# A change to a kernel

A Trainium2 kernel in raw Bass. Each change is traced through the code before it is run; then its result is given, and at the end why.

## The inputs

From the reference program:

~~~python
kernel_name = 'mk_macaron_d1_jaxref_r8_881c6b'
~~~

The reference program's inputs, by name, type and shape:

~~~text
L0_attn_x: float32 [8, 256, 128]
L0_attn_Wq: float32 [128, 1024]
L0_attn_Wk: float32 [128, 256]
L0_attn_Wv: float32 [128, 256]
L0_attn_Wo: float32 [1024, 128]
L0_ffn_router_w: float32 [128, 64]
L0_ffn_gate_w: float32 [64, 128, 64]
L0_ffn_up_w: float32 [64, 128, 64]
L0_ffn_down_w: float32 [64, 64, 128]
L0_ffn_shared_gate_w: float32 [128, 64]
L0_ffn_shared_up_w: float32 [128, 64]
L0_ffn_shared_down_w: float32 [64, 128]
~~~

## The kernel

This version passes the check below. Parts that the changes do not touch are left out, as marked.

~~~python
import concourse.bass as bass
from concourse import mybir
from contextlib import ExitStack
def macaron_block(nc, x_in, wq_in, wkv_in, wo_in, router_in, gu_in, down_in, sg_in, su_in, sd_in, const_in, out):
    f32 = mybir.dt.float32
    bf16 = mybir.dt.bfloat16
    u32 = mybir.dt.uint32
    i32 = mybir.dt.int32
    ALU = mybir.AluOpType
    ACT = mybir.ActivationFunctionType
    AX = mybir.AxisListType.X
    P = 128
    B, T, C = x_in.shape
    TILES = B * T // P
    TPB = T // P
    H, G, D = 16, 4, 64
    E, I, K, CAP = 64, 64, 8, 64
    NG, TOPG = 8, 4
    EG = E // NG
    PAIRS = E // 2
    CH = E * TILES // P
    EC = P // TILES
    ROW = C + E
    EPS, NEG = 1e-5, -1e30
    ctx = ExitStack()
    with ctx:
        def sb(name, shape, dt=f32):
            return ctx.enter_context(nc.sbuf_tensor(name, shape, dt))
        def sem(name):
            return ctx.enter_context(nc.semaphore(name))
        NCONST = const_in.shape[1]
        const = sb("const", [P, NCONST])
        at = [0]
        def piece(n):
            at[0] += n
            return const[:, at[0] - n:at[0]]
        ident = piece(P)
        tri_f, before_f, own_f = piece(P), piece(P), piece(EC)
        tile_start, ones_col, slot_half = piece(1), piece(1), piece(1)
        iota = piece(P)
        causal = piece(2 * P)
        rope_q = piece(T)
        cos_k = piece(TPB * 32).rearrange("p (j r) -> p j r", j=TPB)
        sin_k = piece(TPB * 32).rearrange("p (j r) -> p j r", j=TPB)
        nsin_k = piece(TPB * 32).rearrange("p (j r) -> p j r", j=TPB)
        assert at[0] == NCONST
        tri = sb("tri", [P, P], bf16)
        before = sb("before", [P, P], bf16)
        own = sb("own", [P, EC], bf16)
        ext = sb("ext", [P, CH, 3], bf16)
        iota_b = sb("iota_b", [P, P], bf16)
        wq = sb("wq", [P, H, P])
        wkv = sb("wkv", [P, 2 * G * D])
        wo = sb("wo", [P, H * D // P, C])
        w_router = sb("w_router", [P, E])
        w_gu = sb("w_gu", [P, E, 2 * I])
        w_down = sb("w_down", [P, PAIRS, C])
        w_sg = sb("w_sg", [P, I])
# ... lines 59 to 74 left out
        qT = bufA[:, 0:H * T].rearrange("p (h t) -> p h t", t=T)
# ... lines 76 to 105 left out
        y_left = bufC[:, 2 * 4 * C:4 * 4 * C].rearrange("p (k n) -> p k n", k=2)
        far = sb("far", [P, 1])
        far1 = sb("far1", [1, 1])
        far_i = sb("far_i", [1, 1], i32)
        y_sum = sb("y_sum", [P, 2, C])
        xb = sb("xb", [P, T])
        kvn = hT[:, :, :]
        assert 2 * G * D == 4 * P and TPB == 2
        cut = [0]
        def attn(n):
            cut[0] += n
            return bufB[:, cut[0] - n:cut[0]]
        yT = attn(H // 2 * T).rearrange("p (j t) -> p j t", t=T)
        pT = attn(4 * 3 * P).rearrange("p (k t) -> p k t", t=3 * P)
        sm = attn(2 * 3 * P).rearrange("p (k t) -> p k t", t=3 * P)
        kd = attn(TPB * G * 2 * D).rearrange("p (j g a d) -> p j g a d", j=TPB, g=G, a=2)
# ... lines 122 to 124 left out
        kt1 = bufC[:, n1:n2].rearrange("p (g a r) -> p g a r", g=G, a=2)
        n3 = n2 + G * D
        kt2 = bufC[:, n2:n3].rearrange("p (g a r) -> p g a r", g=G, a=2)
# ... lines 128 to 131 left out
        bank = [ctx.enter_context(nc.psum_tensor(f"bank{i}", [P, 512], f32)) for i in range(8)]
        table = nc.dram_tensor("gather_table", [TILES * P, ROW], f32, kind="Internal").ap()
# ... lines 134 to 191 left out
        s_kvn = sem("kv_next")
        s_v = sem("v")
        s_kpart = sem("k_rope_parts")
        s_rinv = sem("row_sum_inverse")
        s_kr = sem("k_rope")
        s_ktr = sem("kT_psum")
        s_kt = sem("kT")
        s_qp = sem("q_psum")
        s_qr = sem("q_rope")
        s_qk = sem("scores_psum")
        s_max = sem("row_max")
        s_exp = sem("exp")
        s_nrm = sem("normalised")
        s_tr = sem("pT_psum")
        s_pt = sem("pT")
# ... lines 207 to 211 left out
        def wait(eng, s, count):
            if not isinstance(count, int) or count > 0:
                eng.wait_ge(s, count)
        SHARED_BANK = (0, 2, 1, 3)
        LN_TILES = ([range(TILES)], [range(4 * g, 4 * g + 4) for g in range(4)], [range(12), range(12, TILES)])
        PARTS_BEFORE = (0, 1, 5)
        LN_BANK = (0, 4, 0)
        HB = H // 2
        Q_AT = {1: (1, 2), 2: (2, 3), 4: (3, 2), 5: (4, 3), 7: (5, 3), 9: (6, 3), 11: (7, 2)}
        KV_AT, Q0_AT, KT_AT = (6, 8), 12, (13, 14)
        Q_BANK = {p: n for p, n in Q_AT.values()} | {0: 3}
        block = ctx.enter_context(nc.Block())
        @block.sync
        def _(sp):
            x_tiles = x_in.rearrange("b (j p) c -> p (b j) c", p=P)
            for g in range(4):
                sp.dma_start(x[:, 4 * g:4 * g + 4, :], x_tiles[:, 4 * g:4 * g + 4, :]).then_inc(s_x[g], 16)
            sp.dma_start(w_router[:, :], router_in).then_inc(s_wr, 16)
            sp.dma_start(w_sg[:, :], sg_in).then_inc(s_ws, 16)
            sp.dma_start(w_su[:, :], su_in).then_inc(s_ws, 16)
            sp.dma_start(w_sd[0:I, :], sd_in).then_inc(s_ws, 16)
            sp.dma_start(w_sd[I:P, :], sd_in).then_inc(s_ws, 16)
            sp.dma_start(w_gu[:, :, :], gu_in).then_inc(s_wgu, 16)
            sp.dma_start(w_down[:, :, :], down_in).then_inc(s_wd, 16)
            sp.dma_start(wq[:, :, :], wq_in).then_inc(s_wa, 16)
            sp.dma_start(wkv[:, :], wkv_in).then_inc(s_wa, 16)
            sp.dma_start(wo[:, :, :], wo_in.rearrange("(j p) c -> p j c", p=P)).then_inc(s_wa, 16)
            for n in range(2):
                ln = 2 * n
                sp.wait_ge(s_xn, 4 * ln + 4)
                sp.dma_start(table_v[:, :, 0:C], xn[:, :, :]).then_inc(s_tab, 16)
                sp.wait_ge(s_wdn, n + 1)
                sp.dma_start(table_v[:, :, C:ROW], wdense[:, :, :]).then_inc(s_tab, 16)
            sp.wait_ge(s_done, 2)
            sp.dma_start(out.rearrange("b (j p) c -> p (b j) c", p=P), x[:, :, :]).then_inc(s_out, 16)
            sp.wait_ge(s_out, 16)
        @block.gpsimd
        def _(pool):
            def gather(n):
                pool.wait_ge(s_tab, 32 * (n + 1))
                for j in range(PAIRS):
                    if j % 4 == 0:
                        pool.wait_ge(s_tok, CH * n + j // 4 + 1)
                    nc.gpsimd.indirect_dma_start(
                        out=rows[:, j, :], out_offset=None, in_=table,
                        in_offset=bass.IndirectOffsetOnAxis(ap=token_u[:, j:j + 1], axis=0),
                    ).then_inc(s_ga[j // 4], 16)
            def rotate_keys(b):
                for j in range(TPB):
                    wait(pool, s_kvn, b * TPB + (j + 1))
                    wait(pool, s_kr, b * TPB + j)
                    k = kvn[:, j, 0:G * D].rearrange("p (g a r) -> p g a r", g=G, a=2)
                    r3 = [P, G, 32]
                    for a in range(2):
                        nc.gpsimd.tensor_tensor(kt1[:, :, a, :], k[:, :, a, :],
                                                cos_k[:, j, :].unsqueeze(1).to_broadcast(r3), ALU.mult)
                        part = nc.gpsimd.tensor_tensor(kt2[:, :, a, :], k[:, :, 1 - a, :],
                                                       (nsin_k, sin_k)[a][:, j, :].unsqueeze(1).to_broadcast(r3),
                                                       ALU.mult)
                    part.then_inc(s_kpart, 1)
                    pool.wait_ge(s_kpart, b * TPB + (j + 1))
                    wait(pool, s_ktr, (b - 1) * TPB + (j + 1))
                    for a in range(2):
                        last = nc.gpsimd.tensor_tensor(kd[:, j, :, a, :], kt1.rearrange("p g a r -> p g (a r)"),
                                                       kt2.rearrange("p g a r -> p g (a r)"), ALU.add)
                    last.then_inc(s_kr, 1)
            gather(0)
            pool.wait_ge(s_done, 1)
            rotate_keys(0)
            with pool.Fori(1, B) as b:
                rotate_keys(b)
            gather(1)
        @block.tensor
        def _(pe):
            mm = nc.tensor.matmul
            def ln_transposes(ln, g):
                pe.wait_ge(s_xn, 4 * ln + g + 1)
                for t in range(4):
                    last = nc.tensor.transpose(bank[LN_BANK[ln] + g][:, t * P:(t + 1) * P], xn[:, 4 * g + t, :], ident)
                last.then_inc(s_xt, 1)
            def ffn(n):
                ln = 2 * n
                def router(g):
                    pe.wait_ge(s_xnT, 4 * ln + g + 1)
                    for i in range(4 * g, 4 * g + 4):
                        last = mm(bank[4 + i // 8][:, (i % 8) * E:(i % 8 + 1) * E], xnT[:, i * P:(i + 1) * P],
                                  w_router[:, :], start=True, stop=True)
                    if g % 2:
                        last.then_inc(s_rt, 1)
# ... lines 301 to 321 left out
                def shared_down(g):
                    half = g % 2
                    pe.wait_ge(s_sh, 2 * n + g // 2 + 1)
                    for t in range(4):
                        last = mm(bank[SHARED_BANK[g]][:, t * P:(t + 1) * P],
                                  hs[half * I:(half + 1) * I, g // 2, t * P:(t + 1) * P],
                                  w_sd[half * I:(half + 1) * I, :], start=True, stop=True)
                    last.then_inc(s_sdn, 1)
# ... lines 330 to 361 left out
                def gather_transposes(c):
                    pe.wait_ge(s_ga[c], 64 * (n + 1))
                    if c < 2:
                        pe.wait_ge(s_sx, 4 * n + (1, 3)[c])
                    if c >= 2:
                        pe.wait_ge(s_xgT, CH * n + c - 1)
                    for k in range(4):
                        last = nc.tensor.transpose(bank[c % 2][:, k * P:(k + 1) * P], rows[:, 4 * c + k, 0:C], ident)
                    last.then_inc(s_xg, 1)
                def gate_up(c):
                    pe.wait_ge(s_xgT, CH * n + c + 1)
                    if c < 2:
                        pe.wait_ge(s_sx, 4 * n + (2, 4)[c])
                    if c >= 2:
                        pe.wait_ge(s_h, CH * n + c - 1)
                    for k in range(4):
                        for e2 in range(2):
                            e = 2 * (4 * c + k) + e2
                            last = mm(bank[2 + c % 2][e2 * CAP:(e2 + 1) * CAP, k * P:(k + 1) * P],
                                      xgT[:, e * CAP:(e + 1) * CAP], w_gu[:, e, :], start=True, stop=True)
                    last.then_inc(s_gu, 1)
                def hidden_transposes(c):
                    pe.wait_ge(s_h, CH * n + c + 1)
                    if c == 0:
                        pe.wait_ge(s_cmp, CH * (n + 1))
                    if c >= 2:
                        pe.wait_ge(s_hT, CH * n + c - 1)
                    for k in range(4):
                        last = nc.tensor.transpose(bank[4 + c % 2][:, k * P:(k + 1) * P], hidden[:, c % 2, k, :], ident)
                    last.then_inc(s_htp, 1)
                def down(c):
                    pe.wait_ge(s_hT, CH * n + c + 1)
                    if c == 0:
                        pe.wait_ge(s_picked, CH * (n + 1))
                    if c >= 2:
                        pe.wait_ge(s_yall, CH * n + c - 1)
                    for k in range(4):
                        last = mm(bank[6 + c % 2][:, k * C:(k + 1) * C], hT[:, c % 2, k * P:(k + 1) * P],
                                  w_down[:, 4 * c + k, :], start=True, stop=True)
                    last.then_inc(s_dn, 1)
# ... lines 402 to 424 left out
                                last = mm(bank[u][:, 0:3 * C], onehot[:, u, j, :], yw[:, j, :, :],
                                          start=(j == 0), stop=(j == PAIRS - 1))
                            last.then_inc(s_cmb[n], 1)
            def kv_proj(b, j):
                wait(pe, s_xb, b + 1)
                if j == 0:
                    wait(pe, s_qr, (b - 1) * HB + 4)
                else:
                    wait(pe, s_kvn, b * TPB + 1)
                mm(bank[2][:, :], xb[:, j * P:(j + 1) * P], wkv[:, :], start=True, stop=True).then_inc(s_kv, 1)
            def k_transposes(b, j):
                wait(pe, s_kr, b * TPB + (j + 1))
                wait(pe, s_qr, b * HB + j)
                for g in range(G):
                    last = nc.tensor.transpose(bank[2 + j][:, g * P:(g + 1) * P],
                                               kd[:, j, g, :, :].rearrange("p a d -> p (a d)"), ident)
                last.then_inc(s_ktr, 1)
            def q_proj(b, p):
                if p in (1, 2):
                    wait(pe, s_kt, b * 2 + 2)
                elif p == 7:
                    wait(pe, s_kvn, (b + 2) * TPB if not isinstance(b, int) or b < B - 1 else 0)
                    wait(pe, s_qr, b * HB + 4)
                else:
                    wait(pe, s_qr, b * HB + {3: 2, 4: 3, 5: 5, 6: 6, 0: -1}[p])
                xs = xnT[:, b * T:(b + 1) * T] if isinstance(b, int) else xnT[:, bass.ds(b * T, T)]
                for k in range(2):
                    last = mm(bank[Q_BANK[p]][:, k * T:(k + 1) * T], wq[:, 2 * p + k, :], xs, start=True, stop=True)
                last.then_inc(s_qp, 1)
            def qk(b, h):
                if h % 2 == 0:
                    wait(pe, s_qr, b * HB + (h // 2 + 1))
                if h == 0:
                    wait(pe, s_kt, b * 2 + 1)
                wait(pe, s_max, b * H + (h - 1))
                g = h // (H // G)
                mm(bank[h % 2][:, 0:P], qT[:, h, 0:P], kT[:, g, 0:P], start=True, stop=True)
                mm(bank[h % 2][:, P:3 * P], qT[:, h, P:T], kT[:, g, :], start=True, stop=True).then_inc(s_qk, 1)
            def p_transposes(b, k):
                wait(pe, s_nrm, b * H + (k + 1))
                wait(pe, s_pt, b * H + (k - 1))
                for t in range(3):
                    last = nc.tensor.transpose(bank[4 + k % 2][:, t * P:(t + 1) * P],
                                               pr[:, k % 4, t * P:(t + 1) * P], ident)
                last.then_inc(s_tr, 1)
            def pv(b, p):
                wait(pe, s_pt, b * H + (2 * p + 2))
                wait(pe, s_y, b * HB + p)
                if p == 0:
                    wait(pe, s_v, b + 1)
                g = 2 * (p % HB) // (H // G)
                for kt in range(TPB):
                    for k in range(2):
                        o = bank[6][k * D:(k + 1) * D, :]
                        q = pT[:, (2 * p + k) % 4, :]
                        last = mm(o[:, 0:T] if kt == 0 else o[:, P:T], v[:, kt, g * D:(g + 1) * D],
                                  q[:, 0:T] if kt == 0 else q[:, T:3 * P], start=(kt == 0), stop=(kt == TPB - 1))
                last.then_inc(s_pv, 1)
            def o_proj(b, p):
                wait(pe, s_y, b * HB + (p + 1))
                if p == 0:
                    wait(pe, s_oadd, b)
                for j in range(TPB):
                    last = mm(bank[7][:, j * C:(j + 1) * C], yT[:, p % HB, j * P:(j + 1) * P], wo[:, p % HB, :],
                              start=(p % HB == 0 and j == 0), stop=(p % HB == HB - 1 and j == TPB - 1),
                              skip_group_check=True)
                last.then_inc(s_o, 1)
            def attention():
                pe.wait_ge(s_wa, 48)
                def sequence(b, first=False, last=False, tail=False):
                    for h in range(10 if tail else H):
                        if not tail:
                            if h in Q_AT:
                                q_proj(b, Q_AT[h][0])
                            qk(b, h)
                        if h % 2 and (h >= 7 or not first) and (h < 7 or not tail):
                            pv(b, (h - 7) // 2)
                        if (h >= 3 or not first) and (h < 3 or not tail):
                            p_transposes(b, h - 3)
                        if h % 2 == 0 and (h >= 10 or not first):
                            o_proj(b, (h - 10) // 2)
                        if tail and h in (5, 6, 8):
                            ln_transposes(2, (5, 6, 8).index(h))
                        if not last and not tail:
                            if h in KV_AT:
                                kv_proj(b + 1, KV_AT.index(h))
                            if h == Q0_AT:
                                q_proj(b + 1, 0)
                            if h in KT_AT:
                                k_transposes(b + 1, KT_AT.index(h))
# ... lines 515 to 521 left out
                for j in range(TPB):
                    if j == 0:
                        pe.wait_ge(s_kvn, TPB)
                    k_transposes(0, j)
                pe.wait_ge(s_xnT, 8)
# ... lines 527 to 536 left out
        def _(act):
            act.dma_start(const[:, :], const_in).then_inc(s_const, 16)
            def root(ln, part):
                tiles = LN_TILES[ln][part]
                q = slice(tiles[0], tiles[-1] + 1)
                act.wait_ge(s_var, PARTS_BEFORE[ln] + part + 1)
                nc.scalar.activation(std[:, q], std[:, q], ACT.Sqrt).then_inc(s_std, 1)
            def copy_xnT(ln, g):
                act.wait_ge(s_xt, 4 * ln + g + 1)
                nc.scalar.copy(xnT[:, g * 512:(g + 1) * 512], bank[LN_BANK[ln] + g][:, :]).then_inc(s_xnT, 1)
            def ffn(n):
                root(2 * n, n)
# ... lines 549 to 556 left out
                for r in range(2):
                    act.wait_ge(s_sgu, 2 * n + r + 1)
                    nc.scalar.activation(hs[:, r, :], bank[r][:, :], ACT.Silu).then_inc(s_ssilu, 1)
                act.wait_ge(s_inc, n + 1)
                nc.scalar.copy(incl[:, 0:4, :], bank[4][:, :])
                nc.scalar.copy(incl[:, 4:8, :], bank[5][:, :]).then_inc(s_incl, 1)
                def copy_gathered(c):
                    act.wait_ge(s_xg, CH * n + c + 1)
                    nc.scalar.copy(xgT[:, c * 512:(c + 1) * 512], bank[c % 2][:, :]).then_inc(s_xgT, 1)
                for c in range(CH):
                    if c == CH - 1:
                        copy_gathered(0)
                    act.wait_ge(s_R, CH * n + c + 1)
                    act.wait_ge(s_room, CH * n + c + 1)
                    for q in range(4):
                        j = 4 * c + q
# ... lines 573 to 575 left out
                for c in range(CH + 2):
                    if 1 <= c <= CH:
                        k = c - 1
                        act.wait_ge(s_htp, CH * n + k + 1)
                        if k >= 2:
                            act.wait_ge(s_dn, CH * n + k - 1)
                        nc.scalar.copy(hT[:, k % 2, :], bank[4 + k % 2][:, :]).then_inc(s_hT, 1)
                    if c < CH:
                        act.wait_ge(s_gu, CH * n + c + 1)
                        if c >= 2:
                            act.wait_ge(s_h, CH * n + c - 1)
                        nc.scalar.activation(hg[:, c % 2, :].rearrange("p (j i) -> p j i", i=I),
                                             bank[2 + c % 2][:, :].rearrange("p (j i) -> p j i", i=2 * I)[:, :, 0:I],
# ... lines 589 to 591 left out
                    if c >= 2:
                        k = c - 2
                        act.wait_ge(s_left, CH * n + k + 1)
                        nc.scalar.copy(yw[:, 4 * k:4 * k + 4, 1, :], y_left[:, k % 2, :].rearrange("p (j c) -> p j c", c=C))\
                            .then_inc(s_mid, 1)
                    if 1 <= c <= CH:
                        k = c - 1
                        act.wait_ge(s_yall, CH * n + k + 1)
                        nc.scalar.copy(yw[:, 4 * k:4 * k + 4, 0, :], y_all[:, k % 2, :].rearrange("p (j c) -> p j c", c=C))\
                            .then_inc(s_hi, 1)
            def attention():
                def copy_x(b):
                    wait(act, s_kv, b * TPB)
                    src = xnT[:, b * T:(b + 1) * T] if isinstance(b, int) else xnT[:, bass.ds(b * T, T)]
                    nc.scalar.copy(xb[:, :], src).then_inc(s_xb, 1)
                def copy_kv(b, j):
                    wait(act, s_kv, b * TPB + (j + 1))
                    wait(act, s_kr, (b - 1) * TPB + (j + 1))
                    if j == 0:
                        wait(act, s_v, b)
                    nc.scalar.copy(kvn[:, j, :], bank[2][:, :]).then_inc(s_kvn, 1)
                def copy_k(b, g0, g1):
                    wait(act, s_qk, (b - 1) * H + g1 * (H // G))
                    for j in range(TPB):
                        wait(act, s_ktr, b * TPB + (j + 1))
                        last = nc.scalar.copy(kT[:, g0:g1, j * P:(j + 1) * P],
                                              bank[2 + j][:, g0 * P:g1 * P].rearrange("p (g t) -> p g t", t=P))
                    last.then_inc(s_kt, 1)
                def exps(b, h):
                    wait(act, s_max, b * H + (h + 1))
                    wait(act, s_tr, b * H + (h - 3))
                    k, r = h % 2, h % 4
                    nc.scalar.activation(pr[:, r, 0:P], sm[:, k, 0:P], ACT.Exp, bias=nmax[:, k, 0:1],
                                         scale=-1.0, accum_out=rsum[:, r, 0:1])
                    nc.scalar.activation(pr[:, r, P:3 * P], sm[:, k, P:3 * P], ACT.Exp, bias=nmax[:, k, 1:2],
                                         scale=-1.0, accum_out=rsum[:, r, 1:2]).then_inc(s_exp, 1)
                def copy_p(b, k):
                    wait(act, s_tr, b * H + (k + 1))
                    wait(act, s_pv, b * HB + ((k - 4) // 2 + 1))
                    nc.scalar.copy(pT[:, k % 4, :], bank[4 + k % 2][:, 0:3 * P]).then_inc(s_pt, 1)
                def copy_y(b, p):
                    wait(act, s_pv, b * HB + (p + 1))
                    nc.scalar.copy(yT[:, p % HB, :], bank[6][:, 0:T]).then_inc(s_y, 1)
                def sequence(b, first=False, last=False, tail=False):
                    for h in range(7 if tail else H):
                        if h % 2 == 0 and (h >= 8 or not first):
                            copy_y(b, (h - 8) // 2)
                        if tail and h == 3:
                            root(2, 0)
                        if (h >= 3 or not first) and (h < 3 or not tail):
                            copy_p(b, h - 3)
                        if not tail:
                            exps(b, h)
                            if not last and h == H - 1:
                                copy_k(b + 1, G - 1, G)
                        if not last and not tail:
                            if h == 3:
                                copy_x(b + 1)
                            if h in KV_AT:
                                copy_kv(b + 1, KV_AT.index(h))
                            if h == KT_AT[1]:
                                copy_k(b + 1, 0, G - 1)
                root(1, 0)
                root(1, 1)
                copy_xnT(1, 0)
                act.wait_ge(s_xnT, 5)
                copy_x(0)
                root(1, 2)
                copy_kv(0, 0)
                copy_xnT(1, 1)
                root(1, 3)
                copy_kv(0, 1)
                copy_xnT(1, 2)
                copy_xnT(1, 3)
                act.wait_ge(s_xnT, 8)
                copy_k(0, 0, G - 1)
                copy_k(0, G - 1, G)
# ... lines 669 to 679 left out
        def _(dve):
            vec = nc.vector
            steps = [0]
            def step(ins):
                steps[0] += 1
                ins.then_inc(s_dve, 1)
                dve.wait_ge(s_dve, steps[0])
            def statistics(ln, part):
                tiles = LN_TILES[ln][part]
                for i in tiles:
                    if ln == 0 and i % 4 == 0:
                        dve.wait_ge(s_x[i // 4], 16)
                    last = vec.bn_stats(stats[:, i, :], x[:, i, :])
                step(last)
                for i in tiles:
                    last = vec.bn_aggr(meanvar[:, i, :], stats[:, i, :])
                step(last)
                variance(tiles)
            def variance(tiles):
                q = slice(tiles[0], tiles[-1] + 1)
                vec.tensor_scalar(std[:, q], meanvar[:, q, 1], EPS, None, ALU.add).then_inc(s_var, 1)
            def normalise_tokens(ln, part):
                tiles = LN_TILES[ln][part]
                q = slice(tiles[0], tiles[-1] + 1)
                dve.wait_ge(s_std, PARTS_BEFORE[ln] + part + 1)
                step(vec.reciprocal(rstd[:, q], std[:, q]))
                if ln == 2 and part == 0:
                    dve.wait_ge(s_tab, 32)
                for i in tiles:
                    last = vec.tensor_scalar(xn[:, i, :], x[:, i, :], meanvar[:, i, 0:1], rstd[:, i:i + 1],
                                             ALU.subtract, ALU.mult)
                    if i % 4 == 3:
                        last.then_inc(s_xn, 1)
# ... lines 713 to 760 left out
                def one_hot_tiles(c):
                    vec.tensor_tensor(slot_tile[:, c, :, :],
                                      is_from[:, c, :].unsqueeze(1).to_broadcast([P, EC, CAP]),
                                      own[:, :].unsqueeze(2).to_broadcast([P, EC, CAP]), ALU.mult).then_inc(s_slt, 1)
# ... lines 765 to 786 left out
            def shared_add(n, g):
                dve.wait_ge(s_sdn, 4 * n + g + 1)
                vec.scalar_tensor_tensor(
                    out=x[:, 4 * g:4 * g + 4, :], in0=bank[SHARED_BANK[g]][:, :].rearrange("p (i c) -> p i c", c=C), scalar=0.5,
                    in1=x[:, 4 * g:4 * g + 4, :], op0=ALU.mult, op1=ALU.add).then_inc(s_sx, 1)
            def build(n, tile):
                u = tile % 2 if isinstance(tile, int) else tile[1]
                rel = token_rel[:, tile:tile + 1, :] if isinstance(tile, int) \
                    else token_rel[:, bass.ds(tile[0] * 2 + (u + 2), 1), :]
                vec.tensor_tensor(onehot[:, u, :, :], iota_b[:, :].unsqueeze(1).to_broadcast([P, PAIRS, P]),
                                  rel.rearrange("p a j -> p (a j)").unsqueeze(2).to_broadcast([P, PAIRS, P]),
                                  ALU.is_equal).then_inc(s_oh[n], 1)
            def weight_outputs(n, k):
                dve.wait_ge(s_dn, CH * n + k + 1)
                dve.wait_ge(s_wsl, CH * n + k + 1)
                if k >= 2:
                    dve.wait_ge(s_left, CH * n + k - 1)
                vec.tensor_tensor(y_all[:, k % 2, :].rearrange("p (j c) -> p j c", c=C),
                                  bank[6 + k % 2][:, :].rearrange("p (j c) -> p j c", c=C),
                                  wslot[:, 4 * k:4 * k + 4].unsqueeze(2).to_broadcast([P, 4, C]),
                                  ALU.mult).then_inc(s_yall, 1)
# ... lines 808 to 863 left out
            def combine(n):
# ... lines 865 to 869 left out
                with dve.Fori(0, TILES // 2) as it:
                    with dve.If(it * (2 * P) <= last_tile):
                        for u in range(2):
                            dve.wait_ge(s_cmb[n], it * 2 + (u + 1))
                            dve.wait_ge(s_add[n], it * 2 + (u + 1))
                            vec.tensor_reduce(y_sum[:, u, :], bank[u][:, 0:3 * C].rearrange("p (k c) -> p c k", k=3),
                                              AX, ALU.add).then_inc(s_sum[n], 1)
                            with dve.If(it * (2 * P) + 2 * P <= last_tile):
                                build(n, (it, u))
                            dve.wait_ge(s_sum[n], it * 2 + (u + 3))
                            xs = x[:, bass.ds(it * 2 + u, 1), :]
                            vec.tensor_tensor(xs, xs, y_sum[:, u:u + 1, :], ALU.add).then_inc(s_add[n], 1)
                step(vec.memset(far1[:, :], 0.0))
                vec.memset(far1[:, :], 0.0).then_inc(s_done, 1)
            def cast_constants():
                dve.wait_ge(s_const, 16)
                vec.tensor_copy(tri[:, :], tri_f).then_inc(s_cast, 1)
                vec.tensor_copy(before[:, :], before_f).then_inc(s_cast, 1)
                vec.tensor_copy(own[:, :], own_f).then_inc(s_cast, 1)
                vec.tensor_copy(iota_b[:, :], iota)
                vec.memset(hidden[:, :, :, :], 0.0)
                vec.tensor_copy(ext[:, :, 1], tile_start.to_broadcast([P, CH]))
                vec.tensor_copy(ext[:, :, 2], ones_col.to_broadcast([P, CH]))
                step(vec.memset(gmax[:, :, NG:], -1.0))
            def ffn(n):
                statistics(2 * n, n)
                normalise_tokens(2 * n, n)
                if n == 0:
                    cast_constants()
                choose(n)
                slots(n)
                experts(n)
                combine(n)
            def attention():
                statistics(1, 0)
                for part in range(1, 4):
                    statistics(1, part)
                    normalise_tokens(1, part - 1)
                normalise_tokens(1, 3)
                def q_rope(b, p):
                    wait(dve, s_qp, b * HB + (p + 1))
                    vec.tensor_tensor(qT[:, 2 * p:2 * p + 2, :], bank[Q_BANK[p]][:, :].rearrange("p (h t) -> p h t", t=T),
                                      rope_q.unsqueeze(1).to_broadcast([P, 2, T]), ALU.mult).then_inc(s_qr, 1)
                def normalise(b, k, scores_next):
                    r = k % 4
                    wait(dve, s_exp, b * H + (k + 1))
                    vec.reciprocal(rinv[:, r, :], rsum[:, r, :]).then_inc(s_rinv, 1)
                    dve.wait_ge(s_rinv, b * H + (k + 1))
                    vec.tensor_scalar(pr[:, r, 0:P], pr[:, r, 0:P], rinv[:, r, 0:1], None, ALU.mult)
                    if isinstance(scores_next, int) and scores_next > B * H:
                        pass
                    else:
                        dve.wait_ge(s_qk, scores_next)
                    vec.tensor_scalar(pr[:, r, P:3 * P], pr[:, r, P:3 * P], rinv[:, r, 1:2], None, ALU.mult)\
                        .then_inc(s_nrm, 1)
                def row_max(b, h):
                    k = h % 2
                    vec.tensor_tensor_reduce(out=sm[:, k, 0:P], in0=bank[k][:, 0:P], in1=causal[:, P:2 * P],
                                             scale=-0.125, scalar=3e38, op0=ALU.add, op1=ALU.min,
                                             accum_out=nmax[:, k, 0:1])
                    vec.tensor_tensor_reduce(out=sm[:, k, P:3 * P], in0=bank[k][:, P:3 * P], in1=causal,
                                             scale=-0.125, scalar=3e38, op0=ALU.add, op1=ALU.min,
                                             accum_out=nmax[:, k, 1:2]).then_inc(s_max, 1)
                def add_o(b):
                    wait(dve, s_o, (b + 1) * HB)
                    xs = x[:, b * TPB:(b + 1) * TPB, :] if isinstance(b, int) else x[:, bass.ds(b * TPB, TPB), :]
                    vec.tensor_tensor(xs, xs, bank[7][:, 0:TPB * C].rearrange("p (j c) -> p j c", c=C), ALU.add)\
                        .then_inc(s_oadd, 1)
                def early_statistics(h):
                    tiles = LN_TILES[2][0]
                    if h == 0:
                        dve.wait_ge(s_oadd, B - 2)
                    if h < 6:
                        for i in (2 * h, 2 * h + 1):
                            last = vec.bn_stats(stats[:, i, :], x[:, i, :])
                        last.then_inc(s_early, 1)
                    elif h < 8:
                        dve.wait_ge(s_early, 6)
                        for i in range(6 * h - 36, 6 * h - 30):
                            last = vec.bn_aggr(meanvar[:, i, :], stats[:, i, :])
                        last.then_inc(s_early, 1)
                    else:
                        dve.wait_ge(s_early, 8)
                        variance(tiles)
                def sequence(b, first=False, last=False, tail=False):
                    for h in range(2 if tail else H):
                        if h >= 2 or not first:
                            normalise(b, h - 2, b * H + (h + 1))
                        elif not tail:
                            dve.wait_ge(s_qk, b * H + (h + 1))
                        if not tail:
                            row_max(b, h)
                            if h in Q_AT:
                                q_rope(b, Q_AT[h][0])
                            if h == 5:
                                wait(dve, s_pv, b * HB)
                                dve.wait_ge(s_kvn, b * TPB + TPB)
                                vec.tensor_copy(v, kvn[:, :, G * D:2 * G * D]).then_inc(s_v, 1)
                            if not first and h == 8:
                                add_o(b - 1)
                            if last and h < 9:
                                early_statistics(h)
                            if not last and h == Q0_AT:
                                q_rope(b + 1, 0)
                    if tail:
                        normalise_tokens(2, 0)
                        add_o(B - 1)
                q_rope(0, 0)
                sequence(0, first=True)
                with dve.Fori(1, B - 1) as b:
                    sequence(b)
                sequence(B - 1, last=True)
                sequence(B, tail=True)
            ffn(0)
# ... lines 984 to 987 left out
def shape_constants(np):
    P, T, TILES, EC = 128, 256, 16, 8
# ... lines 990 to 993 left out
    cos, sin = np.cos(angle), np.sin(angle)
    ck = cos.reshape(2, P, 32).transpose(1, 0, 2).reshape(P, 64)
    sk = sin.reshape(2, P, 32).transpose(1, 0, 2).reshape(P, 64)
    parts = [
# ... lines 998 to 1000 left out
        p // TILES == np.arange(EC)[None, :],
        p % TILES * P + P // 2,
        np.ones((P, 1)),
        p % 64 + 0.5,
        np.zeros((P, 1)) + q,
        np.zeros((P, P)), np.where(q <= p, 0.0, -1e30),
        np.concatenate([cos, cos, -sin, sin], axis=1).T,
        ck, sk, -sk,
    ]
    return np.ascontiguousarray(np.concatenate([a.astype(np.float32) for a in parts], axis=1))
def kernel(**inputs):
    import numpy as np
    import concourse.bacc as bacc
    from concourse.bass_utils import run_bass_kernel_spmd
    a = {n[3:]: np.asarray(v) for n, v in inputs.items()}
    wq = a["attn_Wq"].reshape(128, 16, 32, 2)
    even, odd = wq[..., 0], wq[..., 1]
    wk = a["attn_Wk"].reshape(128, 4, 32, 2)
    arrays = {
        "x": a["attn_x"],
        "wq": np.concatenate([even, odd, odd, even], axis=2),
        "wkv": np.concatenate([wk.transpose(0, 1, 3, 2).reshape(128, 256), a["attn_Wv"]], axis=1),
        "wo": a["attn_Wo"],
        "router": a["ffn_router_w"],
        "gate_up": np.concatenate([a["ffn_gate_w"], a["ffn_up_w"]], axis=2).transpose(1, 0, 2),
        "down": a["ffn_down_w"].reshape(32, 128, 128).transpose(1, 0, 2),
        "shared_gate": a["ffn_shared_gate_w"],
# ... lines 1028 to 1033 left out
    args = [nc.dram_tensor(f"{n}_dram", v.shape, mybir.dt.from_np(v.dtype), kind="ExternalInput").ap() for n, v in arrays.items()]
    args.append(nc.dram_tensor("result", (8, 256, 128), mybir.dt.float32, kind="ExternalOutput").ap())
# ... lines 1036 to 1039 left out
~~~

## The check

Each version is built for the chip and then run in the instruction-level simulator with its race detector on. The run must end, and the outputs must be finite and agree with the reference within bounds. A version can fail by a data race, a semaphore race, a deadlock, NaN or inf, wrong values, a read of memory that it has not written, or a refusal by the build. The simulator fills memory that was never written with NaN and refuses most reads of bytes that still belong to an earlier tile. The race detector takes semaphore waits and drains, with what follows from them, as order. Queue order serves between TensorE's matmuls and transposes, except in the row-tile case below; on another engine it does not order a compute instruction's write after an earlier compute instruction's read, whatever the distance. It also counts as data races, when nothing orders them, two engines on one PSUM bank and 32-partition quadrant, reads included; two matmuls from different row tiles of one tiling mode into one bank and quadrant; and two Pool instructions in which different Q7 cores both read or both write the same 16 partitions, the cores being counted from each operand's start partition. A wait on an engine's compute instruction covers its earlier compute instructions. Most reads of SBUF or PSUM bytes last written under another tensor's name are refused, padding included.

## Change 1, to the kernel above

~~~diff
--- before.py
+++ after.py
@@ -39,7 +39,7 @@
         tile_start, ones_col, slot_half = piece(1), piece(1), piece(1)
         iota = piece(P)
         causal = piece(2 * P)
-        rope_q = piece(T)
+        cos_q, sin_q = piece(T), piece(T)
         cos_k = piece(TPB * 32).rearrange("p (j r) -> p j r", j=TPB)
         sin_k = piece(TPB * 32).rearrange("p (j r) -> p j r", j=TPB)
         nsin_k = piece(TPB * 32).rearrange("p (j r) -> p j r", j=TPB)
@@ -49,7 +49,7 @@
         own = sb("own", [P, EC], bf16)
         ext = sb("ext", [P, CH, 3], bf16)
         iota_b = sb("iota_b", [P, P], bf16)
-        wq = sb("wq", [P, H, P])
+        wq = sb("wq", [P, H, D])
         wkv = sb("wkv", [P, 2 * G * D])
         wo = sb("wo", [P, H * D // P, C])
         w_router = sb("w_router", [P, E])
@@ -109,6 +109,7 @@
         far_i = sb("far_i", [1, 1], i32)
         y_sum = sb("y_sum", [P, 2, C])
         xb = sb("xb", [P, T])
+        q_raw = sb("q_raw", [P, H // G // 2, T])
         kvn = hT[:, :, :]
         assert 2 * G * D == 4 * P and TPB == 2
         cut = [0]
@@ -197,7 +198,10 @@
         s_ktr = sem("kT_psum")
         s_kt = sem("kT")
         s_qp = sem("q_psum")
-        s_qr = sem("q_rope")
+        s_qc = sem("q_copied")
+        s_qcos = sem("q_cos")
+        s_qsin = sem("q_sin")
+        s_qsin_even = sem("q_sin_even_heads")
         s_qk = sem("scores_psum")
         s_max = sem("row_max")
         s_exp = sem("exp")
@@ -217,9 +221,12 @@
         PARTS_BEFORE = (0, 1, 5)
         LN_BANK = (0, 4, 0)
         HB = H // 2
-        Q_AT = {1: (1, 2), 2: (2, 3), 4: (3, 2), 5: (4, 3), 7: (5, 3), 9: (6, 3), 11: (7, 2)}
+        def heads(g, e2):
+            return qT[:, 4 * g:4 * g + 4, :].rearrange("p (k e) t -> p e k t", e=2)[:, e2]
+        Q_AT = {1: 1, 5: 2, 9: 3}
+        COS_AT = {2: 1, 6: 2, 10: 3}
         KV_AT, Q0_AT, KT_AT = (6, 8), 12, (13, 14)
-        Q_BANK = {p: n for p, n in Q_AT.values()} | {0: 3}
+        Q_BANK = (3, 2, 3, 3)
         block = ctx.enter_context(nc.Block())
         @block.sync
         def _(sp):
@@ -256,30 +263,50 @@
                         out=rows[:, j, :], out_offset=None, in_=table,
                         in_offset=bass.IndirectOffsetOnAxis(ap=token_u[:, j:j + 1], axis=0),
                     ).then_inc(s_ga[j // 4], 16)
-            def rotate_keys(b):
-                for j in range(TPB):
-                    wait(pool, s_kvn, b * TPB + (j + 1))
-                    wait(pool, s_kr, b * TPB + j)
-                    k = kvn[:, j, 0:G * D].rearrange("p (g a r) -> p g a r", g=G, a=2)
-                    r3 = [P, G, 32]
-                    for a in range(2):
-                        nc.gpsimd.tensor_tensor(kt1[:, :, a, :], k[:, :, a, :],
-                                                cos_k[:, j, :].unsqueeze(1).to_broadcast(r3), ALU.mult)
-                        part = nc.gpsimd.tensor_tensor(kt2[:, :, a, :], k[:, :, 1 - a, :],
-                                                       (nsin_k, sin_k)[a][:, j, :].unsqueeze(1).to_broadcast(r3),
-                                                       ALU.mult)
-                    part.then_inc(s_kpart, 1)
-                    pool.wait_ge(s_kpart, b * TPB + (j + 1))
-                    wait(pool, s_ktr, (b - 1) * TPB + (j + 1))
-                    for a in range(2):
-                        last = nc.gpsimd.tensor_tensor(kd[:, j, :, a, :], kt1.rearrange("p g a r -> p g (a r)"),
-                                                       kt2.rearrange("p g a r -> p g (a r)"), ALU.add)
-                    last.then_inc(s_kr, 1)
+            def rotate_keys(b, j):
+                wait(pool, s_kvn, b * TPB + (j + 1))
+                wait(pool, s_kr, b * TPB + j)
+                k = kvn[:, j, 0:G * D].rearrange("p (g a r) -> p g a r", g=G, a=2)
+                r3 = [P, G, 32]
+                for a in range(2):
+                    nc.gpsimd.tensor_tensor(kt1[:, :, a, :], k[:, :, a, :],
+                                            cos_k[:, j, :].unsqueeze(1).to_broadcast(r3), ALU.mult)
+                    part = nc.gpsimd.tensor_tensor(kt2[:, :, a, :], k[:, :, 1 - a, :],
+                                                   (nsin_k, sin_k)[a][:, j, :].unsqueeze(1).to_broadcast(r3), ALU.mult)
+                part.then_inc(s_kpart, 1)
+                pool.wait_ge(s_kpart, b * TPB + (j + 1))
+                wait(pool, s_ktr, (b - 1) * TPB + (j + 1))
+                nc.gpsimd.tensor_tensor(kd[:, j, :, 0, :], kt1.rearrange("p g a r -> p g (a r)"),
+                                        kt2.rearrange("p g a r -> p g (a r)"), ALU.add)
+                for a in range(2):
+                    last = nc.gpsimd.tensor_tensor(kd[:, j, :, 1, (1 - a) * 32:(2 - a) * 32], kt1[:, :, a, :],
+                                                   kt2[:, :, a, :], ALU.add)
+                last.then_inc(s_kr, 1)
+            def sines(b, g):
+                wait(pool, s_qc, b * G + (g + 1))
+                wait(pool, s_kr, (b + 1) * TPB + (1 if g == 3 and not isinstance(b, int) else 0))
+                for e2 in range(2):
+                    if e2 == 1:
+                        wait(pool, s_qsin_even, b * G + (g + 1))
+                    q = slice(e2 * D, (e2 + 1) * D)
+                    last = nc.gpsimd.tensor_tensor(heads(g, e2)[D:P], q_raw[q, :, :],
+                                                   sin_q[q].unsqueeze(1).to_broadcast([D, 2, T]), ALU.mult)
+                    last.then_inc((s_qsin_even, s_qsin)[e2], 1)
+                wait(pool, s_qsin, b * G + (g + 1))
             gather(0)
             pool.wait_ge(s_done, 1)
-            rotate_keys(0)
-            with pool.Fori(1, B) as b:
-                rotate_keys(b)
+            rotate_keys(0, 0)
+            rotate_keys(0, 1)
+            sines(0, 0)
+            with pool.Fori(0, B - 1) as b:
+                sines(b, 1)
+                sines(b, 2)
+                rotate_keys(b + 1, 0)
+                sines(b, 3)
+                rotate_keys(b + 1, 1)
+                sines(b + 1, 0)
+            for g in range(1, G):
+                sines(B - 1, g)
             gather(1)
         @block.tensor
         def _(pe):
@@ -428,32 +455,33 @@
             def kv_proj(b, j):
                 wait(pe, s_xb, b + 1)
                 if j == 0:
-                    wait(pe, s_qr, (b - 1) * HB + 4)
+                    wait(pe, s_qc, (b - 1) * G + 2)
                 else:
                     wait(pe, s_kvn, b * TPB + 1)
                 mm(bank[2][:, :], xb[:, j * P:(j + 1) * P], wkv[:, :], start=True, stop=True).then_inc(s_kv, 1)
             def k_transposes(b, j):
                 wait(pe, s_kr, b * TPB + (j + 1))
-                wait(pe, s_qr, b * HB + j)
+                if j == 1:
+                    wait(pe, s_qc, b * G + 1)
                 for g in range(G):
                     last = nc.tensor.transpose(bank[2 + j][:, g * P:(g + 1) * P],
                                                kd[:, j, g, :, :].rearrange("p a d -> p (a d)"), ident)
                 last.then_inc(s_ktr, 1)
-            def q_proj(b, p):
-                if p in (1, 2):
+            def q_proj(b, g):
+                if g == 1:
                     wait(pe, s_kt, b * 2 + 2)
-                elif p == 7:
-                    wait(pe, s_kvn, (b + 2) * TPB if not isinstance(b, int) or b < B - 1 else 0)
-                    wait(pe, s_qr, b * HB + 4)
-                else:
-                    wait(pe, s_qr, b * HB + {3: 2, 4: 3, 5: 5, 6: 6, 0: -1}[p])
+                elif g != 2:
+                    wait(pe, s_qc, b * G + g)
                 xs = xnT[:, b * T:(b + 1) * T] if isinstance(b, int) else xnT[:, bass.ds(b * T, T)]
                 for k in range(2):
-                    last = mm(bank[Q_BANK[p]][:, k * T:(k + 1) * T], wq[:, 2 * p + k, :], xs, start=True, stop=True)
+                    last = mm(bank[Q_BANK[g]][:, k * T:(k + 1) * T],
+                              wq[:, 4 * g + 2 * k:4 * g + 2 * k + 2, :].rearrange("p h d -> p (h d)"), xs,
+                              start=True, stop=True)
                 last.then_inc(s_qp, 1)
             def qk(b, h):
-                if h % 2 == 0:
-                    wait(pe, s_qr, b * HB + (h // 2 + 1))
+                if h % 4 == 0:
+                    wait(pe, s_qcos, b * G + (h // 4 + 1))
+                    wait(pe, s_qsin, b * G + (h // 4 + 1))
                 if h == 0:
                     wait(pe, s_kt, b * 2 + 1)
                 wait(pe, s_max, b * H + (h - 1))
@@ -495,7 +523,7 @@
                     for h in range(10 if tail else H):
                         if not tail:
                             if h in Q_AT:
-                                q_proj(b, Q_AT[h][0])
+                                q_proj(b, Q_AT[h])
                             qk(b, h)
                         if h % 2 and (h >= 7 or not first) and (h < 7 or not tail):
                             pv(b, (h - 7) // 2)
@@ -610,6 +638,11 @@
                     if j == 0:
                         wait(act, s_v, b)
                     nc.scalar.copy(kvn[:, j, :], bank[2][:, :]).then_inc(s_kvn, 1)
+                def copy_q(b, g):
+                    wait(act, s_qp, b * G + (g + 1))
+                    wait(act, s_qcos, b * G + g)
+                    wait(act, s_qsin, b * G + g)
+                    nc.scalar.copy(q_raw.rearrange("p k t -> p (k t)"), bank[Q_BANK[g]][:, :]).then_inc(s_qc, 1)
                 def copy_k(b, g0, g1):
                     wait(act, s_qk, (b - 1) * H + g1 * (H // G))
                     for j in range(TPB):
@@ -644,7 +677,11 @@
                             exps(b, h)
                             if not last and h == H - 1:
                                 copy_k(b + 1, G - 1, G)
+                        if not tail and h in Q_AT:
+                            copy_q(b, Q_AT[h])
                         if not last and not tail:
+                            if h == Q0_AT:
+                                copy_q(b + 1, 0)
                             if h == 3:
                                 copy_x(b + 1)
                             if h in KV_AT:
@@ -658,6 +695,7 @@
                 copy_x(0)
                 root(1, 2)
                 copy_kv(0, 0)
+                copy_q(0, 0)
                 copy_xnT(1, 1)
                 root(1, 3)
                 copy_kv(0, 1)
@@ -906,10 +944,13 @@
                     statistics(1, part)
                     normalise_tokens(1, part - 1)
                 normalise_tokens(1, 3)
-                def q_rope(b, p):
-                    wait(dve, s_qp, b * HB + (p + 1))
-                    vec.tensor_tensor(qT[:, 2 * p:2 * p + 2, :], bank[Q_BANK[p]][:, :].rearrange("p (h t) -> p h t", t=T),
-                                      rope_q.unsqueeze(1).to_broadcast([P, 2, T]), ALU.mult).then_inc(s_qr, 1)
+                def cosines(b, g):
+                    wait(dve, s_qc, b * G + (g + 1))
+                    for e2 in range(2):
+                        q = slice(e2 * D, (e2 + 1) * D)
+                        last = vec.tensor_tensor(heads(g, e2)[0:D], q_raw[q, :, :],
+                                                 cos_q[q].unsqueeze(1).to_broadcast([D, 2, T]), ALU.mult)
+                    last.then_inc(s_qcos, 1)
                 def normalise(b, k, scores_next):
                     r = k % 4
                     wait(dve, s_exp, b * H + (k + 1))
@@ -959,8 +1000,8 @@
                             dve.wait_ge(s_qk, b * H + (h + 1))
                         if not tail:
                             row_max(b, h)
-                            if h in Q_AT:
-                                q_rope(b, Q_AT[h][0])
+                            if h in COS_AT:
+                                cosines(b, COS_AT[h])
                             if h == 5:
                                 wait(dve, s_pv, b * HB)
                                 dve.wait_ge(s_kvn, b * TPB + TPB)
@@ -969,12 +1010,12 @@
                                 add_o(b - 1)
                             if last and h < 9:
                                 early_statistics(h)
-                            if not last and h == Q0_AT:
-                                q_rope(b + 1, 0)
+                            if not last and h == Q0_AT + 1:
+                                cosines(b + 1, 0)
                     if tail:
                         normalise_tokens(2, 0)
                         add_o(B - 1)
-                q_rope(0, 0)
+                cosines(0, 0)
                 sequence(0, first=True)
                 with dve.Fori(1, B - 1) as b:
                     sequence(b)
@@ -1004,7 +1045,8 @@
         p % 64 + 0.5,
         np.zeros((P, 1)) + q,
         np.zeros((P, P)), np.where(q <= p, 0.0, -1e30),
-        np.concatenate([cos, cos, -sin, sin], axis=1).T,
+        np.concatenate([cos] * 4, axis=1).T,
+        np.concatenate([sin, -sin, sin, -sin], axis=1).T,
         ck, sk, -sk,
     ]
     return np.ascontiguousarray(np.concatenate([a.astype(np.float32) for a in parts], axis=1))
@@ -1018,7 +1060,7 @@
     wk = a["attn_Wk"].reshape(128, 4, 32, 2)
     arrays = {
         "x": a["attn_x"],
-        "wq": np.concatenate([even, odd, odd, even], axis=2),
+        "wq": np.concatenate([even, odd], axis=2),
         "wkv": np.concatenate([wk.transpose(0, 1, 3, 2).reshape(128, 256), a["attn_Wv"]], axis=1),
         "wo": a["attn_Wo"],
         "router": a["ffn_router_w"],
~~~

### Trace

1. Hunks in order.
- `rope_q` becomes `cos_q, sin_q`; `const` grows by T = 256 columns.
- `wq` shrinks to [P, H, D]; new `q_raw` [128, 2, 256] fp32.
- `s_qr` is replaced by `s_qc`, `s_qcos`, `s_qsin`, `s_qsin_even`.
- New `heads(g, e2)`, `Q_AT`, `COS_AT`, `Q_BANK = (3, 2, 3, 3)`.
- Pool: `rotate_keys(b, j)` writes the swapped second half of `kd`; new `sines` writes `qT[D:P]`; new loop order.
- PE: the waits of `kv_proj`, `k_transposes`, `q_proj` and `qk` move to the new semaphores; one projection per group g.
- ACT: new `copy_q`, bank to `q_raw`.
- DVE: `q_rope` becomes `cosines`, writing `qT[0:D]`.
- Host: two table parts; `wq` is [even, odd].

2. Space and constants. Per partition `wq` drops 4 KiB, `const` gains 1 KiB and `q_raw` adds 2 KiB, a net decrease. Two parts of 256 columns match two `piece(T)`, so the `NCONST` assert holds.

3. Arithmetic. `q_proj` puts head 4g+2k+e2 on partitions e2·64.., column block k, which `heads` maps back as head index (k e). Rows 0:64 hold [qe·c, qo·c] against k [ke', ko']. Rows 64:128 hold [qe·s, −qo·s] against the swapped half [ko', ke']. The sum is ke'(qe·c − qo·s) + ko'(qo·c + qe·s), the same as before. The values are right if ordered.

4. Operands. `q_raw[q]` and `cos_q[q]` or `sin_q[q]` start on the same partition, 0 or 64, so no DVE instruction has inputs in different quadrants. Pool touches SBUF only. Whether the builder accepts a Pool output starting at 64 with inputs at 0 is not shown, and the Trainium skill does not say.

5. Counts per sequence. `s_qp`, `s_qc`, `s_qcos`, `s_qsin` each rise 4 in the order g = 0..3; ACT and DVE issue (b+1, 0) last. `copy_q(0,1)` waits `s_qp`≥2, `s_qcos`≥1, `s_qsin`≥1; `copy_q(1,0)` waits 5, 4, 4. So `q_raw` is rewritten only after both readers finish. The first `s_qsin` increment sits on the e2=1 instruction, which waits `s_qsin_even`, so both Pool reads are covered.

6. Banks. `q_proj(b,1)` on bank 2 waits `s_kt`≥2b+2, both `copy_k`. `q_proj(b,2)` on bank 3 has no wait of its own. The earlier readers are `copy_q(b,0)`, which comes before `cosines(b,0)` and is waited by `qk(b,0)`, and `copy_k`, waited at h=1. `q_proj(b,3)` waits `s_qc`≥4b+3, and `q_proj(b+1,0)` waits 4b+4. `kv_proj(b+1,0)` waits 4b+2 = `copy_q(b,1)`. `k_transposes(b+1,0)` follows `s_kr`, which follows `copy_kv(b+1,0)`. `copy_kv(b+1,1)` precedes `copy_q(b+1,0)` on ACT, but only j=1 waits for that copy. Is j=0 on bank 2 ordered after `copy_kv(b+1,1)`? At h=13, `qk(b,12)` has waited `s_max`≥16b+11. `row_max(10)` follows `normalise(8)`, which waits `exps(8)`; `copy_kv` at h=8 comes after `exps(8)`, so this does not yet close it. At h=13 `p_transposes(b,10)` waits `s_nrm`≥16b+11, which follows `exps(10)`, later than that copy on ACT. Closed.

7. Overwrite of `qT` across sequences. `cosines(b+1,0)` and `sines(b+1,0)` follow `copy_q(b+1,0)` and hence `s_qp` from a matmul issued after `qk(b,0..3)`; matmuls complete in program order. Groups 1 to 3 follow likewise from matmuls of the next sequence.

8. Deadlock in steady state. `rotate_keys(b+1,0)` needs `copy_kv` at ACT h=6, which needs only `qk(b,6)`. `sines(b,2)` precedes it and needs `copy_q` at h=5. `sines(b,3)` waits `s_kr`≥2b+3, its own previous block. `qk(b,12)` gets `sines(b,3)` after ACT h=9. `sines(b+1,0)` waits `s_kr`≥2b+4 by its argument (b+2)·2, just met. In the tail, `sines(7,g)` waits 16, the total. No cycle appears.

9. Prologue. ACT runs `copy_kv(0,0)`, `copy_q(0,0)`, `copy_xnT(1,1)`. PE lines 515 to 521 and 527 to 536 are left out, and they hold the position of `q_proj(0,0)`. The printed `k_transposes(0,1)` formerly waited `s_qr`≥1, so `q_proj(0,0)` lies before it. If it lies right after `ln_transposes(1,1)` that is harmless unless it waits on `s_xnT` beyond 5 or on `s_kvn`≥2. This cannot be decided from the printed lines.

10. Pool against Pool under the core rule, cores counted from each operand's start partition. In `sines` e2=0 the output covers partitions 64:128 with cores 0 to 3, the inputs 0:64. In e2=1 the inputs are 64:128 with cores 0 to 3. The two are ordered by `s_qsin_even`, and the closing `wait(pool, s_qsin, ...)` orders them before whatever follows, including `gather(1)`. At entry, `rotate_keys` uses cores 4 to 7 on partitions 64:128. `sines` waits `s_kr` covering the last such block: 2 for (0,0), 2b+3 for g=3 inside the loop where b is a register, 2b+4 for (b+1,0), 2b+2 for g=1, 2. Every neighbour pair is fenced.

11. Inside `rotate_keys`, the three adds read `kt1`, `kt2` after `s_kpart` and write disjoint columns of `kd`: a=0 to 32:64, a=1 to 0:32. All start at partition 0. The next block's writes of `kt1` wait `s_kr`≥2b+j. Closed.

12. DVE and Pool both read `q_raw` in SBUF and write disjoint partitions of `qT`; no conflict. Is the Pool write to `qT`, in `bufA`, ordered after FFN use? Pool waits `s_done`≥1 first. Later FFN reuse by other engines follows `qk`, which waits `s_qsin`. The constants: `sin_q` is read after `s_done`, which follows DVE's `s_const` wait.

13. `cosines` neighbours on DVE. It reads `q_raw` after `s_qc` and increments on its second instruction, covering the first. `cosines(b,1)` at h=2 needs ACT h=1, after `exps(1)`, which needs `row_max(1)`, already done. `cosines(b+1,0)` at h=13 needs ACT h=12. The removed `q_rope` read PSUM; that read is now on ACT. Bank 3 and bank 2 readers are then ACT only, and removed `s_kvn` wait of p=7 guarded bank 2, unused by g=3.

14. Semaphore races. ACT waits on `s_qcos` and `s_qsin` at 4b+g; the next increment needs the copy that follows the wait. PE's `s_qsin` wait has one producer engine incrementing by 1 in order. Pool's self-waits follow their own increments.

15. Weighing. No printed line yields a certain fault. The riskiest new access is the partition-shifted Pool write in `sines`, closed by `wait(pool, s_qsin_even, ...)`, the `s_kr` entry wait and the trailing `s_qsin` wait. Remaining risks are the builder's treatment of shifted operands and the unseen PE prologue. The version is expected to pass.

Verdict before the run: it passes the check (chance of passing: 66 in 100).

### Result

The version passed the check.

## Why change 1 passed

A near version failed with a data race:

~~~text
RaceCondition: Serialization hazard (Pool instruction with Q7 core 0 reading SBUF partitions 64-79 then Pool instruction with Q7 core 4 reading SBUF partitions 64-79): the earlier instruction is Pool instruction #57 and engine Pool is only synchronized with Pool instructions through #56 when the current instruction issues; two Q7 cores both reading, or both writing, the same 16 SBUF partitions at the same time can corrupt data and hang the Pool engine (seen on trn2 hardware). Make the Pool engine wait for the earlier instruction's completion before it issues the current one.
Earlier instruction:
[cut]
~~~

From that version to this one:

~~~diff
--- before.py
+++ after.py
@@ -285,5 +285,4 @@
             def sines(b, g):
                 wait(pool, s_qc, b * G + (g + 1))
-                wait(pool, s_qsin, b * G + g)
                 wait(pool, s_kr, (b + 1) * TPB + (1 if g == 3 and not isinstance(b, int) else 0))
                 for e2 in range(2):
@@ -294,4 +293,5 @@
                                                    sin_q[q].unsqueeze(1).to_broadcast([D, 2, T]), ALU.mult)
                     last.then_inc((s_qsin_even, s_qsin)[e2], 1)
+                wait(pool, s_qsin, b * G + (g + 1))
             gather(0)
             pool.wait_ge(s_done, 1)
~~~

The tightest place is the Pool queue where `sines` is followed by `rotate_keys`. The rule comes from the message: two Q7 cores must not both read, or both write, the same 16 partitions unless a completion wait separates the instructions. Cores count from each operand's start partition, so the e2=1 instruction of `sines` reads partitions 64-79 of `q_raw` and `sin_q` with core 0, while `rotate_keys` starts at partition 0 and reads 64-79 with core 4.

The near version had only an entry wait, `wait(pool, s_qsin, b * G + g)`, which fences `sines` against the previous `sines`. The printed message is cut before it names the pair, but the Pool code fixes it. The e2=1 instruction is the only one whose inputs start at partition 64, so it is #57; #56 is the e2=0 one covered by `s_qsin_even`, and the later one is the first multiply of `rotate_keys`. The first such place in call order is `sines(b, 2)` before `rotate_keys(b + 1, 0)`. That block waits `s_kr`≥2b+2 and `s_kvn`≥2b+3; neither needs `s_qsin` to reach 4b+3.

The closing `wait(pool, s_qsin, b * G + (g + 1))` holds Pool until the e2=1 instruction completes, whatever follows. Before the change, `rotate_keys` had only operands starting at partition 0, so cores never crossed. The hazard is real on trn2; behaviour of the shifted operands on a chip is not run.

The trace in hindsight. The forecast was right. Step 10 decided it: it applied the core rule and named the closing `s_qsin` wait, the line the near version lacked.

Step 8 is false in "needs only `qk(b,6)`": `copy_kv(b+1,0)` waits `s_kv`≥2b+3, `s_kr`≥2b+1 and `s_v`≥b+1. The `s_kv` count comes from `kv_proj(b + 1, 0)`, which PE issues after `qk(b,6)`. None of the three needs a Pool instruction later than `sines(b, 1)`, so no cycle follows. Step 13's "ACT only" for the readers of banks 2 and 3 holds inside attention alone: `shared_add` reads both banks on DVE in the FFN.

Step 9 rested on the left-out PE prologue and guessed where `q_proj(0,0)` stands; step 12 rested on left-out uses of `bufA`. The result settles, for the build and simulator only, the prologue order and step 4's doubt about an output starting at partition 64 with inputs at 0.

To carry over. When a change adds a Pool compute instruction with an operand starting at a partition other than 0, count the Q7 cores from each operand's start and check for a completion wait or an explicit drain between it and every earlier and later Pool instruction in the real call order with which different cores both read or both write the same 16 partitions, not only the previous and the next one. A wait at a helper's entry does not cover the helper's own instructions, issued after that wait, against a different helper that follows it.
